# Fused token mixing, relative-position attention and routed expert feed-forward block

A Trainium2 kernel in raw Bass, and a series of changes to it. Each change is traced through the code, then its result is given.

The kernel runs 8 batch items as rounds. Each engine walks the same list from `schedule`, so that the attention part of item b overlaps the expert feed-forward of the item before it. PE makes every matrix product and transpose into the eight banks of `S`, ACT does exponentials and most copies out, DVE does normalisation, maxima, routing and accumulation, Pool does small sums and band windows, and SP issues most DMAs. One SBUF buffer `Z` is shared by many zones over the rounds: projections, their bf16 parts, `p_t`, attention outputs and staged weights. Skewed relative-position bands and split operands pass through DRAM buffers such as `d_parts`, `d_band_s` and `d_band_w`. Every ordering between engines is a counted semaphore, and `Signal.at(b, k)` gives the count for step k of round b.

## The inputs

The reference program's inputs, by name, type and shape:

~~~text
x: float32 [8, 64, 256, 4]
x_txt: int32 [8, 128]
L0_tok_Wq_w: float32 [64, 64]
L0_tok_Wq_b: float32 [64]
L0_tok_Wk_w: float32 [64, 64]
L0_tok_Wk_b: float32 [64]
L0_tok_Wv_w: float32 [64, 64]
L0_tok_Wv_b: float32 [64]
L0_tok_w_bias: float32 [256, 256]
L0_tok_out_w: float32 [256, 256]
L0_tok_out_b: float32 [256]
L0_tok_ln_g: float32 [256]
L0_tok_ln_b: float32 [256]
L0_tok_local_mask: bool [256, 256]
L0_txt_W_E: float32 [50257, 256]
L0_attn_Wq: float32 [256, 256]
L0_attn_bq: float32 [256]
L0_attn_Wk: float32 [256, 256]
L0_attn_bk: float32 [256]
L0_attn_Wv: float32 [256, 256]
L0_attn_bv: float32 [256]
L0_attn_Wo: float32 [256, 256]
L0_attn_bo: float32 [256]
L0_attn_emb_rel_k: float32 [1, 9, 16]
L0_attn_emb_rel_v: float32 [1, 9, 16]
L0_ffn_Wg: float32 [8, 256, 256]
L0_ffn_Wu: float32 [8, 256, 256]
L0_ffn_Wd: float32 [8, 256, 256]
L0_ffn_Wr: float32 [256, 8]
L0_ffn_temperature: float32 [1]
~~~

## The kernel

This version passes the check below. Parts that the changes do not touch are left out, as marked.

~~~python
from contextlib import ExitStack
import numpy as np
import concourse.bass as bass
from concourse import mybir
F32 = mybir.dt.float32
F32R = mybir.dt.float32r
BF16 = mybir.dt.bfloat16
I32 = mybir.dt.int32
U8 = mybir.dt.uint8
ALU = mybir.AluOpType
ACT = mybir.ActivationFunctionType
AX = mybir.AxisListType.X
P = 128
NB = 8
F, L, H = 64, 256, 4
E = H * F
KT = E // P
TXT = 128
T = L + TXT
TT = T // P
IT = L // P
AH, AD = 16, 16
WIN = 4
NJ = 2 * WIN + 1
NE = 8
FI = 256
FT = FI // P
SLOTS = 6
KST = SLOTS * AD
Q_PART = [0, 0, 1, 0, 2, 1]
K_PART = [0, 1, 0, 2, 0, 1]
BL = 32
WD_ = BL + 2 * WIN
ROW = WD_ * AH
BT = 64
WB = BT + 2 * WIN
ROWB = WB * AH
RJ = NJ * AH
BPITCH = BL * ROW + BL * AH
LEAD = 4096
BAND = LEAD + (T // BL) * BPITCH + 8192
PAD = WIN
TP = T + 2 * PAD
GRP = 4
PTS = 6
VC = AD + 1
EPS = 1e-5
ITEMS = AH * TT // 2
WINS = P // BL
N_LOADS = (9, 4, 13 + P // AD + NJ)
N_ZERO = 7
N_CONSTS = 8
FILL_MIX = [("residual", 0), ("mix_in", 0), ("turn_x2", 0), ("mix_sums", 0), ("router", 1), ("mix_out", 2),
            ("router_rest", 2), ("mix_norm", 3), ("norm_stats", 2), ("turn_norm", 2), ("project_qk", 2),
            ("project_rel", 1), ("project_v", 9)]
FILL_MAXIMA = [1] * 16 + [0] * 8
FILL_NEGATE = 3
FILL_OUT = [("turn_outputs", 2), ("turn_weights", 3), ("rel_values", 5), ("turn_attn", 0)]
R_DIST = 4
ZONE_LO = float(np.float32(0.5 - np.log(4.0 / 3.0)))
ZONE_HI = 0.5
CENTER = float(np.float32(1.0 / np.e))
class Signal:
    def __init__(self, sem, n, unit=1, first=0):
        self.sem, self.n, self.unit, self.first = sem, n, unit, first
    def at(self, b, k):
        return b * (self.n * self.unit) + k * self.unit + self.first
def fusion_block(nc, a, out):
    ctx = ExitStack()
    def sb(name, shape, dt=F32):
        return ctx.enter_context(nc.sbuf_tensor(name, shape, dt))
    def ps(name, shape, dt=F32):
        return ctx.enter_context(nc.psum_tensor(name, shape, dt))
    def sem(name):
        return ctx.enter_context(nc.semaphore(name))
    def sig(name, n, unit=1, first=0):
        return Signal(sem(name), n, unit, first)
    with ctx:
# ... lines 79 to 136 left out
        ZF = 8192
        Z = sb("scratch", [P, ZF])
        def zone(start, *dims, rows=P):
            n = int(np.prod(dims))
            v = Z[0:rows, start:start + n]
            names = "abcd"[:len(dims)]
            if len(dims) > 1:
                v = v.rearrange(f"p ({' '.join(names)}) -> p {' '.join(names)}",
                                **{c: d for c, d in zip(names[1:], dims[1:])})
            return v
        p_t = zone(0, PTS, TT, TP)[:, :, :, PAD:PAD + T]
        ek, ekv = zone(0, IT, E), zone(512, IT, E)
        eq, dd, y_t = zone(1024, KT, L), zone(1536, KT, L), zone(2048, KT, L)
        xn = zone(4928, TT, E)
        xn_t = zone(5696, KT, T)
        qf, kf = zone(2304, KT, T), zone(3072, KT, T)
        rest = zone(4928, KT, T)
        rel_log = zone(3840, TT, RJ)
        parts = [Z[:, at:at + KT * T // 2].bitcast(BF16).rearrange("p (m t) -> p m t", m=KT)
                 for at in range(0, 6 * KT * T // 2, KT * T // 2)]
        rel_w = zone(0, TT, RJ)
        rwt0, rwt1 = zone(512, T), zone(896, T, rows=RJ - P)
        attn, attn_t = zone(1280, TT, E), zone(4800, KT, T)
        rden = zone(2048, TT, AH)
        xn2 = zone(5600, TT, E)
        rt = [zone(6400 + 32 * i, TT, NE) for i in range(9)]
        rsum = zone(6700, TT)
        rpair = zone(6720, TT, NE, NE)
        rpair2 = zone(6920, TT, NE, NE)
        emb_k_rows = zone(7640, NJ)
        emb_v_rows0, emb_v_rows1 = zone(7656, AD), zone(7672, AD)
        staged_w = [zone(n * NE // 2 * KT * FI, NE // 2, KT, FI) for n in range(2)]
        rel_log_b = Z[:, 4272:4272 + TT * RJ // 2].bitcast(BF16).rearrange("p (i r) -> p i r", i=TT)
        BAND_AT = ZF - TT * ROWB // 2
        band_t = Z[:, BAND_AT:ZF].bitcast(BF16).rearrange("p (i w h) -> p i w h", i=TT, h=AH)
        S = ps("S", [P, 8, 512])
        O, G, U = S[:, 3], S[:, 6], S[:, 7]
        D = S[:, 4:6]
        d_parts = nc.dram_tensor("d_parts", [6, E, T], BF16, kind="Internal").ap()
        d_neg = nc.dram_tensor("d_neg", [2, 2, AH // 2, T], BF16, kind="Internal").ap()
        d_band_t = nc.dram_tensor("d_band_t", [T * ROWB], BF16, kind="Internal").ap()
        d_band_s = nc.dram_tensor("d_band_s", [BAND], F32, kind="Internal").ap()
        d_band_w = nc.dram_tensor("d_band_w", [BAND], F32, kind="Internal").ap()
        def dram(t, offset, *dims):
            return bass.AP(tensor=t.tensor, offset=offset, ap=[list(d) for d in dims])
        loaded = [sem(f"loaded{g}") for g in range(3)]
        gu_loaded = [sem(f"gu_loaded{n}") for n in range(4)]
        wd_loaded, zeroed = sem("wd_loaded"), sem("zeroed")
        zero_ready, ones_ready, psum_clear = sem("zero_ready"), sem("ones_ready"), sem("psum_clear")
        mask_float, wb_masked, ew_exp = sem("mask_float"), sem("wb_masked"), sem("ew_exp")
        ew_turned, ew_ready, resid_ready = sem("ew_turned"), sem("ew_ready"), sem("resid_ready")
# ... lines 188 to 232 left out
        R_STEPS = 24
# ... lines 234 to 248 left out
        def tiles_of(n):
            h = 2 * (n // 3)
            return (((h, 0), (h, 1)), ((h, 2), (h + 1, 2)), ((h + 1, 0), (h + 1, 1)))[n % 3]
        def schedule(attention, ffn):
# ... lines 253 to 256 left out
            def flush():
                while late:
                    steps.append(late.pop(0))
            def fill(n):
                for _ in range(min(n, len(left))):
                    unit = left.pop(0)
                    flush()
                    if owed and unit[0] == "down" and unit[2]:
                        steps.append(("negated", owed.pop()))
                    steps.append(unit)
                    if unit[0] in after:
                        late.append((after[unit[0]],) + unit[1:])
                        seen[unit[0]] += 1
            if not attention:
                steps += [("residual",), ("turn_x2",), ("router",)]
                fill(3)
                steps += [("router_rest",)]
                fill(len(left))
                flush()
                return steps + [("store",)]
            for name, n in FILL_MIX:
                if name not in LATE_STEPS or ffn:
                    steps.append((name,))
                fill(n)
                if name == "mix_out" and not ffn:
                    steps.append(("prepare",))
            if not ffn:
                steps.append(("weights",))
            for n in range(ITEMS):
                steps.append(("maxima", n))
                fill(FILL_MAXIMA[n])
                if n == ITEMS // 2 + 1:
                    flush()
                    steps.append(("negate", 0, dict(seen)))
                    owed.append(0)
            if not ffn:
                steps.append(("weights_ready",))
            flush()
            steps.append(("negate", 1, dict(seen)))
            owed[:] = [1]
            fill(FILL_NEGATE)
            flush()
            for n in range(ITEMS):
                steps.append(("attend", n, dict(seen)))
                g, at = divmod(n - 7, 6)
                if g >= 0 and at < TT:
                    steps.append(("values", g, at, dict(seen)))
# ... lines 304 to 315 left out
        LATE_STEPS = ("residual", "turn_x2", "router", "router_rest", "gate", "up", "down", "hidden",
                      "accumulate", "store")
        def rounds(engine, parts):
            def do(step, b, f):
                part = parts.get(step[0])
                if part is not None:
                    part(f if step[0] in LATE_STEPS else b, *step[1:])
# ... lines 323 to 329 left out
        def acc_of(parts):
            return TT * (parts // 2) + 2 * (parts % 2)
        def later(b):
            return not isinstance(b, int)
        block = ctx.enter_context(nc.Block())
        @block.sync
        def _(sp):
# ... lines 337 to 373 left out
            def load(g):
                assert len(groups[g]) == N_LOADS[g]
                with nc.allow_non_contiguous_dma(reason="small bias and embedding columns, once"):
                    for dst, src in groups[g]:
                        sp.dma_start(dst, src).then_inc(loaded[g], 16)
            load(0)
            def mix_in(b):
                if later(b):
                    sp.wait_ge(mix_pe.sem, mix_pe.at(b - 1, 7))
# ... lines 383 to 402 left out
            def prepare(b):
                sp.dma_start(w_d[:], a["L0_ffn_Wd"].rearrange("e (k p) n -> p e k n", p=P)
                             ).then_inc(wd_loaded, 16)
            def project_rel(b):
                if not later(b):
                    sp.wait_ge(zeroed, N_ZERO * 16)
                def part_out(n, done, k, out):
                    sp.wait_ge(done.sem, done.at(b, k))
                    sp.dma_start(d_parts[n].rearrange("(m p) t -> p m t", p=P), parts[n]
                                 ).then_inc(out.sem, 16)
                def stack(st, base, order):
                    for n in range(SLOTS):
                        sp.dma_start(
                            st[AD * n:AD * (n + 1)],
                            d_parts[base + order[n]].rearrange("(h d) t -> d h t", d=AD)
                        ).then_inc(stacked.sem, 16)
                part_out(0, proj_act, 3, q_out)
                part_out(1, split, 2, q_out)
                part_out(2, split, 3, q_out)
                part_out(3, proj_act, 9, k_out)
                sp.wait_ge(proj_act.sem, proj_act.at(b, 10))
                for c in range(P // BT):
                    sp.dma_start(
                        dram(d_band_t, c * BT * ROWB, (ROWB + AH, BT), (P * ROWB, TT), (1, RJ)),
                        rel_log_b[c * BT:(c + 1) * BT]).then_inc(rel_t_out.sem, 16)
                if later(b):
                    sp.wait_ge(sc_pe.sem, sc_pe.at(b - 1, ITEMS))
                sp.wait_ge(q_out.sem, q_out.at(b, 3))
                stack(q_st, 0, Q_PART)
                part_out(4, split, 5, k_out)
                part_out(5, split, 6, k_out)
                sp.wait_ge(rel_t_out.sem, rel_t_out.at(b, P // BT))
                sp.dma_start(band_t.rearrange("p i w h -> p i (w h)"),
                             dram(d_band_t, 0, (ROWB, P), (P * ROWB, TT), (1, ROWB))
                             ).then_inc(band_t_in.sem, 16)
                for i in range(TT):
                    sp.dma_start(
                        dram(d_band_s, LEAD + (i * P) * (ROW + AH) - WIN * ROW + WIN * AH,
                             (ROW + AH, P), (ROW, NJ), (1, AH)),
                        rel_log[:, i].rearrange("p (j h) -> p j h", j=NJ)).then_inc(rel_s_out.sem, 16)
                sp.wait_ge(k_out.sem, k_out.at(b, 3))
                stack(k_st, 3, K_PART)
                sp.wait_ge(rel_s_out.sem, rel_s_out.at(b, TT))
                if later(b):
                    sp.wait_ge(sc_add.sem, sc_add.at(b - 1, 4 * ITEMS))
                for c in range(P // BL):
                    sp.dma_start(
                        band_s[c * BL:(c + 1) * BL].rearrange("p i w h -> p i (w h)"),
                        dram(d_band_s, LEAD + c * BPITCH, (ROW, BL), (P // BL * BPITCH, TT), (1, ROW))
                    ).then_inc(band_s_in.sem, 16)
            def weights(b):
                sp.wait_ge(proj_pe.sem, proj_pe.at(b, 10))
                sp.wait_ge(consts, N_CONSTS)
                for n in range(4):
                    half = slice(n % 2 * NE // 2, (n % 2 + 1) * NE // 2)
                    if n >= 2:
                        sp.wait_ge(gu_low, n - 1)
                    sp.dma_start(staged_w[n % 2], a[("L0_ffn_Wg", "L0_ffn_Wu")[n // 2]][half].rearrange(
                        "e (k p) n -> p e k n", p=P)).then_inc(gu_loaded[n], 16)
            def negate(b, half, seen):
                sp.wait_ge(neg_act.sem, neg_act.at(b, half + 1))
                sp.wait_ge(neg_dve.sem, neg_dve.at(b, half + 1))
                sp.dma_start(d_neg[half].rearrange("i h t -> h i t"), neg_max[:]
                             ).then_inc(neg_out.sem, 16)
                sp.wait_ge(neg_out.sem, neg_out.at(b, half + 1))
                sp.dma_start(q_st[KST:KST + 2, half * AH // 2:(half + 1) * AH // 2], d_neg[half]
                             ).then_inc(neg_in[half].sem, 16)
# ... lines 470 to 483 left out
            def store(f):
                sp.wait_ge(acc_done.sem, acc_done.at(f, NE * TT))
                sp.dma_start(out[f].rearrange("(i p) e -> p i e", p=P), res[:]).then_inc(stored.sem, 16)
# ... lines 487 to 491 left out
        def _(pe):
            def turn(dst, src, rows=P):
                return pe.transpose(dst, src, ident[0:rows, 0:rows])
            pe.wait_ge(loaded[0], 16 * N_LOADS[0])
            pe.wait_ge(ew_exp, 1)
            for si in range(IT):
# ... lines 498 to 500 left out
                last.then_inc(ew_turned, 1)
            def mix_in(b):
                if not later(b):
                    pe.wait_ge(ones_ready, 1)
# ... lines 505 to 514 left out
                mm.then_inc(mix_pe.sem, 1)
            def mix_sums(b):
                if not later(b):
                    pe.wait_ge(psum_clear, 1)
# ... lines 519 to 529 left out
                mm.then_inc(mix_pe.sem, 1)
            def mix_out(b):
                if not later(b):
                    pe.wait_ge(loaded[1], 16 * N_LOADS[1])
                    pe.wait_ge(resid_ready, H)
                pe.wait_ge(mix_dve.sem, mix_dve.at(b, 5))
                for i in range(IT):
# ... lines 537 to 543 left out
                    mm.then_inc(mix_pe.sem, 1)
            def turned(src, ready, steps, done, b, bank=0):
                pe.wait_ge(ready.sem, ready.at(b, steps))
                for k in range(KT):
                    for i in range(TT):
                        last = turn(S[:, bank + k, i * P:(i + 1) * P], src[:, i, k * P:(k + 1) * P])
                    last.then_inc(done.sem, 1)
            def turn_norm(b):
                turned(xn, ln2, 3 * TT, xt_pe, b)
            banks = [S[:, 2], S[:, 0], S[:, 1], O]
            def project_qk(b):
                if not later(b):
                    pe.wait_ge(loaded[2], 16 * N_LOADS[2])
                    pe.wait_ge(consts, N_CONSTS)
                pe.wait_ge(xt_act.sem, xt_act.at(b, 2))
                for n, (w, m) in enumerate([(w_q, 0), (w_q, 1), (w_k, 0), (w_k, 1)]):
                    for k in range(KT):
                        mm = pe.matmul(banks[n][:, 0:T], w[:, k, m * P:(m + 1) * P], xn_t[:, k, :],
                                       start=(k == 0), stop=(k == KT - 1))
                    mm.then_inc(proj_pe.sem, 1)
            def project_rel(b):
                for i, copied in enumerate((2, 2, 4)):
                    pe.wait_ge(proj_act.sem, proj_act.at(b, copied))
                    for m in range(KT):
                        mm = pe.matmul(banks[i][:, 0:RJ], qf[:, m, i * P:(i + 1) * P],
                                       rel_k[:, m].rearrange("p j h -> p (j h)"),
                                       start=(m == 0), stop=(m == KT - 1))
                    mm.then_inc(proj_pe.sem, 1)
            def project_v(b):
                for i in range(TT):
                    pe.wait_ge(proj_act.sem, proj_act.at(b, 5 + i))
                    for k in range(KT):
                        mm = pe.matmul(banks[(3 + i) % 4][:, 0:E], xn_t[:, k, i * P:(i + 1) * P],
                                       w_v[:, k, :], start=(k == 0), stop=(k == KT - 1))
                    mm.then_inc(proj_pe.sem, 1)
            def maxima(b, n):
                if n == 0:
                    pe.wait_ge(stacked.sem, stacked.at(b, 2 * SLOTS))
                    pe.wait_ge(band_t_in.sem, band_t_in.at(b, 1))
                    pe.wait_ge(v_done.sem, v_done.at(b, TT))
                    pe.wait_ge(proj_act.sem, proj_act.at(b, 8))
                if n >= 2:
                    pe.wait_ge(max_done.sem, max_done.at(b, n - 1))
# ... lines 587 to 599 left out
            def weights_ready(b):
                pe.wait_ge(wd_loaded, 16)
                pe.wait_ge(gu_high, 4)
                pe.wait_ge(gu_low, 4)
            def negate(b, half, seen):
# ... lines 605 to 612 left out
                last.then_inc(neg_pe.sem, 1)
            def negated(b, half):
                pe.wait_ge(neg_dve.sem, neg_dve.at(b, half + 1))
            def attend(b, n, seen):
# ... lines 617 to 631 left out
            def values(b, g, i, seen):
# ... lines 633 to 643 left out
                if i == TT - 1:
                    mm.then_inc(pv_done.sem, 1)
            def turn_weights(b):
                pe.wait_ge(relw_in.sem, relw_in.at(b, TT))
                for i in range(TT):
                    last = turn(O[:, i * P:(i + 1) * P], rel_w[:, i, 0:P])
                last.then_inc(rw_pe.sem, 1)
                for i in range(TT):
                    last = turn(S[0:RJ - P, 0, i * P:(i + 1) * P], rel_w[:, i, P:RJ])
                last.then_inc(rw_pe.sem, 1)
            def turn_outputs(b):
                pe.wait_ge(o_copied.sem, o_copied.at(b, AH // GRP))
                for i in (1, 2):
                    for g in range(AH // GRP):
                        last = turn(S[:, i, g * P:(g + 1) * P], o_sb[:, g, i * P:(i + 1) * P])
                    last.then_inc(ot_pe.sem, 1)
            def rel_values(b):
                pe.wait_ge(rw_act.sem, rw_act.at(b, 2))
                for g in range(AH // GRP):
                    last = turn(S[:, 0, g * P:(g + 1) * P], o_sb[:, g, 0:P])
                last.then_inc(ot_pe.sem, 1)
                for n, i in enumerate((1, 2, 0)):
# ... lines 666 to 669 left out
                    pe.matmul(O[:, 0:E], rwt1[:, i * P:(i + 1) * P],
                              rel_v1[:].rearrange("p h d -> p (h d)"), start=False, stop=True
                              ).then_inc(or_pe.sem, 1)
            def turn_attn(b):
                turned(attn, att_dve, 3 * TT, at_pe, b)
            def residual(b):
                pe.wait_ge(at_act.sem, at_act.at(b, 2))
                pe.wait_ge(acc_done.sem, acc_done.at(b - 1, NE * TT))
                for i in range(TT):
                    dst = D[:, i // 2, (i % 2) * E:(i % 2 + 1) * E]
                    for k in range(KT):
                        mm = pe.matmul(dst, attn_t[:, k, i * P:(i + 1) * P], w_o[:, k, :],
                                       start=(k == 0), stop=(k == KT - 1))
                    mm.then_inc(wo_pe.sem, 1)
            def turn_x2(b):
                turned(xn2, ln3, 3 * TT, x2_pe, b, 6)
            def router(b):
                pe.wait_ge(x2_hi_done.sem, x2_hi_done.at(b, 2))
                pe.wait_ge(x2_lo_done.sem, x2_lo_done.at(b, 2))
# ... lines 689 to 708 left out
            def gate(f, n):
                hidden_tile(f, n, G, wg_hi, wg_lo, gate_pe, silu_done)
            def up(f, n):
                hidden_tile(f, n, U, wu_hi, wu_lo, up_pe, h_done)
# ... lines 713 to 733 left out
        def _(act):
            act.wait_ge(wb_masked, 1)
            nc.scalar.activation(zone(1024, IT, L), zone(0, IT, L), ACT.Exp).then_inc(ew_exp, 1)
            act.wait_ge(ew_turned, IT)
            nc.scalar.activation(ew_t[:], S[:, 0:IT, 0:L], ACT.Copy).then_inc(ew_ready, 1)
            def mix_in(b):
                for i in range(IT):
                    act.wait_ge(mix_pe.sem, mix_pe.at(b, i + 1))
                    nc.scalar.activation(ek[:, i].rearrange("p (h d) -> p h d", h=H),
                                         S[:, i].rearrange("p (h c) -> p h c", h=H)[:, :, 0:F],
                                         ACT.Exp).then_inc(mix_act.sem, 1)
                act.wait_ge(mix_pe.sem, mix_pe.at(b, 3))
                nc.scalar.activation(eq, S[:, 2].rearrange("p (m t) -> p m t", m=KT), ACT.Exp,
                                     scale=-1.0).then_inc(mix_act.sem, 1)
            def prepare(b):
                act.wait_ge(loaded[2], 16 * N_LOADS[2])
                nc.scalar.activation(bq4[:], bq4[:], ACT.Copy, scale=AD ** -0.5).then_inc(consts, 1)
                nc.scalar.activation(wr_hi[:], w_r[:], ACT.Copy).then_inc(wr_high, 1)
            def turn_norm(b):
                if not later(b):
                    act.wait_ge(consts, N_CONSTS)
                for k in range(KT):
                    act.wait_ge(xt_pe.sem, xt_pe.at(b, k + 1))
                    nc.scalar.activation(xn_t[:, k], S[:, k, 0:T], ACT.Copy).then_inc(xt_act.sem, 1)
            banks = [S[:, 2], S[:, 0], S[:, 1], O]
            def project_qk(b):
                for n in range(4):
                    act.wait_ge(proj_pe.sem, proj_pe.at(b, n + 1))
                    dst, bias, scale = (qf, bq4, AD ** -0.5) if n < 2 else (kf, bk1, 1.0)
                    nc.scalar.activation(dst[:, n % 2], banks[n][:, 0:T], ACT.Identity,
                                         bias=bias[:, n % 2:n % 2 + 1], scale=scale
                                         ).then_inc(proj_act.sem, 1)
                    if n == 1:
                        act.wait_ge(proj_act.sem, proj_act.at(b, 2))
                        nc.scalar.activation(parts[0], qf, ACT.Copy).then_inc(proj_act.sem, 1)
            def project_rel(b):
                for i in range(TT):
                    act.wait_ge(proj_pe.sem, proj_pe.at(b, 5 + i))
                    nc.scalar.activation(rel_log[:, i], banks[i][:, 0:RJ], ACT.Copy
                                         ).then_inc(proj_act.sem, 1)
                act.wait_ge(proj_act.sem, proj_act.at(b, 5))
                nc.scalar.activation(parts[3], kf, ACT.Copy).then_inc(proj_act.sem, 1)
                act.wait_ge(proj_act.sem, proj_act.at(b, 8))
                nc.scalar.activation(rel_log_b, rel_log, ACT.Copy).then_inc(proj_act.sem, 1)
            def weights(b):
                for n in range(4):
                    hi = (wg_hi, wu_hi)[n // 2]
                    act.wait_ge(gu_loaded[n], 16)
                    nc.scalar.activation(hi[:, n % 2 * NE // 2:(n % 2 + 1) * NE // 2], staged_w[n % 2],
                                         ACT.Copy).then_inc(gu_high, 1)
            def negate(b, half, seen):
                act.wait_ge(neg_pe.sem, neg_pe.at(b, half + 1))
                if half:
                    act.wait_ge(neg_out.sem, neg_out.at(b, 1))
                elif later(b):
                    act.wait_ge(neg_out.sem, neg_out.at(b - 1, 2))
                nc.scalar.activation(neg_max[:, 0], S[0:AH // 2, 5, 0:T], ACT.Copy, scale=-1.0
                                     ).then_inc(neg_act.sem, 1)
# ... lines 792 to 803 left out
            def copy(b, g):
                act.wait_ge(pv_done.sem, pv_done.at(b, g + 1))
                nc.scalar.activation(o_sb[:, g], S[:, 6 + g % 2, 0:T], ACT.Copy).then_inc(o_copied.sem, 1)
            def turn_weights(b):
                act.wait_ge(rw_pe.sem, rw_pe.at(b, 1))
                nc.scalar.activation(rwt0, O[:, 0:T], ACT.Copy).then_inc(rw_act.sem, 1)
                act.wait_ge(rw_pe.sem, rw_pe.at(b, 2))
                nc.scalar.activation(rwt1, S[0:RJ - P, 0, 0:T], ACT.Copy).then_inc(rw_act.sem, 1)
            def turn_attn(b):
                for k in range(KT):
                    act.wait_ge(at_pe.sem, at_pe.at(b, k + 1))
                    nc.scalar.activation(attn_t[:, k], S[:, k, 0:T], ACT.Copy).then_inc(at_act.sem, 1)
            def turn_x2(b):
                for k in range(KT):
                    act.wait_ge(x2_pe.sem, x2_pe.at(b, k + 1))
                    nc.scalar.activation(x2_hi[:, k], S[:, 6 + k, 0:T], ACT.Copy).then_inc(x2_hi_done.sem, 1)
            def router(b):
                act.wait_ge(r_pe.sem, r_pe.at(b, 1))
                nc.scalar.activation(rt[0], S[:, 5, 0:TT * NE].rearrange("p (i e) -> p i e", i=TT),
                                     ACT.Exp, scale=neg_temp[:]).then_inc(r_act.sem, 1)
                act.wait_ge(r_dve.sem, r_dve.at(b, R_DIST))
                nc.scalar.activation(rt[4], rt[3], ACT.Exp, scale=-1.0 / 0.1).then_inc(r_act.sem, 1)
                nc.scalar.activation(rt[5], rt[3], ACT.Exp, scale=-1.0 / 0.3).then_inc(r_act.sem, 1)
            def gate(f, n):
                act.wait_ge(gate_pe.sem, gate_pe.at(f, n + 1))
                if n:
                    act.wait_ge(h_done.sem, h_done.at(f, n))
                nc.scalar.activation(silu[:], G[:, 0:T], ACT.Silu).then_inc(silu_done.sem, 1)
# ... lines 832 to 836 left out
        def _(dve):
# ... lines 838 to 851 left out
            def stats(b, sg, k, src, tiles):
                for i in range(tiles):
                    dve.bn_stats(stat[:, i], src(i)).then_inc(sg.sem, 1)
                dve.wait_ge(sg.sem, sg.at(b, k + tiles))
                dve.memset(spare[:, 0:1], 0.0)
                for i in range(tiles):
                    dve.bn_aggr(mv[:, i], stat[:, i]).then_inc(sg.sem, 1)
            def norm(b, sg, rooted, src, dst, tiles):
                dve.wait_ge(rooted.sem, rooted.at(b, 2))
                for i in range(tiles):
                    dve.tensor_scalar(dst(i), src(i), mv[:, i, 0:1], rstd[:, i:i + 1], ALU.subtract,
                                      ALU.mult).then_inc(sg.sem, 1)
            def mix_in(b):
                for i in range(IT):
                    dve.wait_ge(mix_act.sem, mix_act.at(b, i + 1))
                    dve.tensor_tensor(ekv[:, i].rearrange("p (h d) -> p h d", h=H),
                                      ek[:, i].rearrange("p (h d) -> p h d", h=H),
                                      S[:, i].rearrange("p (h c) -> p h c", h=H)[:, :, F:2 * F],
                                      ALU.mult).then_inc(mix_dve.sem, 1)
            def mix_sums(b):
                dve.wait_ge(mix_act.sem, mix_act.at(b, 3))
                dve.wait_ge(mix_pe.sem, mix_pe.at(b, 4))
# ... lines 874 to 881 left out
            def mixed(i):
                return S[:, 1, i * E:(i + 1) * E]
            def mix_out(b):
                dve.wait_ge(mix_pe.sem, mix_pe.at(b, 7))
                stats(b, mix_dve, 5, mixed, IT)
            def mix_norm(b):
                norm(b, mix_dve, mix_root, mixed, lambda i: hid[:, i], IT)
            def prepare(b):
# ... lines 890 to 904 left out
                dve.tensor_copy(ident_b[:], ident[:]).then_inc(consts, 1)
            def norm_stats(b):
                dve.wait_ge(hid_ready.sem, hid_ready.at(b, 5))
                stats(b, ln2, 0, lambda i: hid[:, i], TT)
            def turn_norm(b):
                norm(b, ln2, ln2_root, lambda i: hid[:, i], lambda i: xn[:, i], TT)
            banks = [O, S[:, 2], S[:, 0]]
            def project_rel(b):
                for n, (src, p3) in enumerate(((qf, parts[0:3]), (kf, parts[3:6]))):
                    k = 3 * n
                    dve.wait_ge(proj_act.sem, proj_act.at(b, (3, 9)[n]))
                    if n:
                        dve.wait_ge(split.sem, split.at(b, k))
                    dve.tensor_tensor(rest, src, p3[0], ALU.subtract).then_inc(split.sem, 1)
                    dve.wait_ge(split.sem, split.at(b, k + 1))
                    dve.tensor_copy(p3[1], rest).then_inc(split.sem, 1)
                    dve.wait_ge(split.sem, split.at(b, k + 2))
                    dve.tensor_tensor(p3[2], rest, p3[1], ALU.subtract).then_inc(split.sem, 1)
            def project_v(b):
                for i in range(TT):
                    dve.wait_ge(proj_pe.sem, proj_pe.at(b, 8 + i))
                    dve.tensor_tensor(v_one[:, i, :, 0:AD],
                                      banks[i][:, 0:E].rearrange("p (h d) -> p h d", h=AH),
                                      bv_all[:].rearrange("p (h d) -> p h d", h=AH), ALU.add
                                      ).then_inc(v_done.sem, 1)
            def maxima(b, n):
                dve.wait_ge(max_pe.sem, max_pe.at(b, n + 1))
                (h, i), (h2, _) = tiles_of(n)
                dst = maxima_sb[:, i, h:h + 2] if h2 > h else maxima_sb[:, 0:2, h]
                c0 = 2 * (n % 2)
                dve.tensor_reduce(dst, S[:, c0:c0 + 2, PAD:PAD + T], AX, ALU.max).then_inc(max_done.sem, 1)
            def negate(b, half, seen):
                dve.wait_ge(neg_act.sem, neg_act.at(b, half + 1))
                dve.scalar_tensor_tensor(neg_max[:, 1], S[0:AH // 2, 5, 0:T], -1.0, neg_max[:, 0],
                                         ALU.mult, ALU.subtract).then_inc(neg_dve.sem, 1)
            def attend(b, n, seen):
# ... lines 941 to 944 left out
                for c in range(P // BL):
# ... lines 946 to 951 left out
                    dve.tensor_tensor(win, win, band, ALU.add).then_inc(sc_add.sem, 1)
            def rel_values(b):
                for n, i in enumerate((1, 2, 0)):
                    dve.wait_ge(or_pe.sem, or_pe.at(b, n + 1))
                    dve.wait_ge(ot_pe.sem, ot_pe.at(b, n + 1))
                    heads = S[:, i].rearrange("p (h d) -> p h d", h=AH)
                    dve.tensor_copy(attn[:, i], O[:, 0:E]).then_inc(att_dve.sem, 1)
                    dve.reciprocal(rden[:, i], heads[:, :, AD]).then_inc(att_dve.sem, 1)
                    dve.wait_ge(att_dve.sem, att_dve.at(b, 3 * n + 2))
                    av = attn[:, i].rearrange("p (h d) -> p h d", h=AH)
                    dve.tensor_tensor(av, av, heads[:, :, 0:AD], ALU.add).then_inc(att_mid.sem, 1)
                    dve.wait_ge(att_mid.sem, att_mid.at(b, n + 1))
                    dve.tensor_tensor(av, av, rden[:, i].unsqueeze(2).broadcast_to([P, AH, AD]), ALU.mult
                                      ).then_inc(att_dve.sem, 1)
            def residual(b):
                dve.wait_ge(stored.sem, stored.at(b - 1, 1))
                dve.wait_ge(hid_bo.sem, hid_bo.at(b, 1))
# ... lines 969 to 973 left out
                stats(b, ln3, 0, lambda i: res[:, i], TT)
            def turn_x2(b):
                norm(b, ln3, ln3_root, lambda i: res[:, i], lambda i: xn2[:, i], TT)
                for k in range(KT):
                    dve.wait_ge(x2_hi_done.sem, x2_hi_done.at(b, k + 1))
                    dve.tensor_tensor(x2_lo[:, k], S[:, 6 + k, 0:T], x2_hi[:, k].bitcast(F32), ALU.subtract
                                      ).then_inc(x2_lo_done.sem, 1)
            def stepper(b, k):
                def step(ins):
                    k[0] += 1
                    ins.then_inc(r_dve.sem, 1)
                    dve.wait_ge(r_dve.sem, r_dve.at(b, k[0]))
                return step
            ex, inh, zone_, dist, w, fb, rank, fbw = rt[0:8]
            def router(b):
                k = [0]
                step = stepper(b, k)
# ... lines 991 to 997 left out
                step(dve.scalar_tensor_tensor(zone_, inh, ZONE_LO, zone_, ALU.is_ge, ALU.mult))
            def router_rest(b):
                k = [R_DIST + 2]
                step = stepper(b, k)
                def each(x):
                    return x.unsqueeze(2).broadcast_to([P, TT, NE])
# ... lines 1004 to 1027 left out
            def hidden(f, n):
                dve.wait_ge(silu_done.sem, silu_done.at(f, n + 1))
                dve.wait_ge(up_pe.sem, up_pe.at(f, n + 1))
                if n >= 3:
                    dve.wait_ge(down_pe.sem, down_pe.at(f, 2 * ((n - 3) // FT + 1)))
                dve.tensor_tensor(hT[:, n % 3], silu[:], U[:, 0:T], ALU.mult).then_inc(h_done.sem, 1)
            def accumulate(f, e, part):
                dve.wait_ge(down_pe.sem, down_pe.at(f, 2 * e + part + 1))
                if e and part == 0:
                    dve.wait_ge(acc_done.sem, acc_done.at(f, TT * e))
                for i in ((0, 1), (2,))[part]:
                    dve.scalar_tensor_tensor(res[:, i], D[:, i // 2, (i % 2) * E:(i % 2 + 1) * E],
                                             wgt[:, i, e:e + 1], res[:, i], ALU.mult, ALU.add
                                             ).then_inc(acc_done.sem, 1)
            rounds(dve, {"mix_in": mix_in, "mix_sums": mix_sums, "mix_out": mix_out, "mix_norm": mix_norm,
                         "prepare": prepare, "norm_stats": norm_stats, "turn_norm": turn_norm,
                         "project_rel": project_rel, "project_v": project_v, "maxima": maxima,
                         "negate": negate, "attend": attend, "rel_values": rel_values, "residual": residual,
                         "turn_x2": turn_x2, "router": router, "router_rest": router_rest,
                         "hidden": hidden, "accumulate": accumulate})
        @block.gpsimd
        def _(pool):
            for n, (dst, value) in enumerate(((one, 1.0), (eps, EPS), (neg_half, -0.5),
                                              (root_e, float(E) ** 0.5))):
                nc.gpsimd.memset(dst[:], value).then_inc(pool_consts, 1)
            nc.gpsimd.memset(v_one[:], 1.0).then_inc(pool_consts, 1)
            nc.gpsimd.memset(Z[:, NE * KT * FI:4928], 0.0).then_inc(pool_consts, 1)
            pool.wait_ge(pool_consts, 6)
            nc.gpsimd.memset(k_st[KST:KST + 2], 1.0).then_inc(pool_consts, 1)
            pool.wait_ge(pool_consts, 7)
            def root(b, stats, steps, done, tiles):
                pool.wait_ge(stats.sem, stats.at(b, steps))
                nc.gpsimd.tensor_tensor(rstd[:, 0:tiles], mv[:, 0:tiles, 1], eps[:].broadcast_to([P, tiles]),
                                        ALU.add).then_inc(done.sem, 1)
                pool.wait_ge(done.sem, done.at(b, 1))
                nc.gpsimd.tensor_tensor(rstd[:, 0:tiles], rstd[:, 0:tiles],
                                        neg_half[:].broadcast_to([P, tiles]), ALU.pow
                                        ).then_inc(done.sem, 1)
            def mix_in(b):
                pool.wait_ge(idx_loaded.sem, idx_loaded.at(b, 1))
                if later(b):
                    pool.wait_ge(hid_ready.sem, hid_ready.at(b - 1, 5))
                nc.gpsimd.tensor_tensor(spare[:, 1:2], one[:], one[:], ALU.mult)
                pool.indirect_dma_start(txt_row[:], None, a["L0_txt_W_E"],
                                        bass.IndirectOffsetOnAxis(ap=txt_idx[:, 0:1], axis=0)
                                        ).then_inc(txt_loaded.sem, 16)
            def mix_sums(b):
                pool.wait_ge(txt_loaded.sem, txt_loaded.at(b, 1))
                if later(b):
                    pool.wait_ge(res_ready.sem, res_ready.at(b - 1, TT))
                nc.gpsimd.tensor_tensor(hid[:, IT], txt_row[:], root_e[:].broadcast_to([P, E]), ALU.mult
                                        ).then_inc(hid_ready.sem, 1)
            def mix_out(b):
                root(b, mix_dve, 5 + 2 * IT, mix_root, IT)
            def mix_norm(b):
                if not later(b):
                    pool.wait_ge(loaded[1], 16 * N_LOADS[1])
                for i in range(IT):
                    pool.wait_ge(mix_dve.sem, mix_dve.at(b, 5 + 2 * IT + 1 + i))
                    nc.gpsimd.tensor_tensor(hid[:, i], hid[:, i], ln_g[:], ALU.mult).then_inc(hid_ready.sem, 1)
                    pool.wait_ge(hid_ready.sem, hid_ready.at(b, 2 + 2 * i))
                    nc.gpsimd.tensor_tensor(hid[:, i], hid[:, i], ln_b[:], ALU.add).then_inc(hid_ready.sem, 1)
            def norm_stats(b):
                root(b, ln2, 2 * TT, ln2_root, TT)
            def project_rel(b):
                if not later(b):
                    pool.wait_ge(loaded[2], 16 * N_LOADS[2])
                pool.wait_ge(ln2.sem, ln2.at(b, 3 * TT))
                nc.gpsimd.tensor_tensor(hid[:], hid[:], bo_all[:].unsqueeze(1).broadcast_to([P, TT, E]),
                                        ALU.add).then_inc(hid_bo.sem, 1)
            def weights(b):
                for n in range(4):
                    hi, lo = ((wg_hi, wg_lo), (wu_hi, wu_lo))[n // 2]
                    half = slice(n % 2 * NE // 2, (n % 2 + 1) * NE // 2)
                    pool.wait_ge(gu_high, n + 1)
                    nc.gpsimd.tensor_tensor(lo[:, half], staged_w[n % 2], hi[:, half].bitcast(F32),
                                            ALU.subtract).then_inc(gu_low, 1)
                pool.wait_ge(gu_low, 4)
            def attend(b, n, seen):
                if n % 3 < 2:
                    return
                pair = n // 3
                if n == 2:
                    if later(b):
                        pool.wait_ge(win_out.sem, win_out.at(b - 1, 4))
                    else:
                        pool.wait_ge(zeroed, 16 * N_ZERO)
                pool.wait_ge(exp_done.sem, exp_done.at(b, n + 1))
                for c in range(P // BL):
                    rows = slice(c * BL, (c + 1) * BL)
                    if c or pair:
                        pool.wait_ge(win_done.sem, win_done.at(b, WINS * pair + c))
                    else:
                        pool.wait_ge(hid_bo.sem, hid_bo.at(b, 1))
                    slot = 2 * pair % PTS
                    win = bass.AP(tensor=Z, offset=Z[rows].offset + slot * TT * TP + PAD + c * BL - WIN,
# ... lines 1124 to 1127 left out
                    ).then_inc(win_done.sem, 1)
            def residual(b):
                root(b, ln3, 2 * TT, ln3_root, TT)
            rounds(pool, {"mix_in": mix_in, "mix_sums": mix_sums, "mix_out": mix_out,
                          "mix_norm": mix_norm, "norm_stats": norm_stats, "project_rel": project_rel,
                          "weights": weights, "attend": attend, "residual": residual})
_NAMES = ["x", "L0_tok_w_bias", "L0_tok_Wk_b", "L0_tok_Wv_b", "L0_tok_Wq_b", "L0_tok_out_w", "L0_tok_out_b",
# ... lines 1135 to 1137 left out
def kernel(**inputs):
# ... lines 1139 to 1148 left out
    data["head_of_row"] = (row[:, None, None] // AD + (P // AD) * np.arange(KT)[None, :, None]
                           == np.arange(AH)[None, None, :]).astype(np.float32)
# ... lines 1151 to 1155 left out
    for name, array in data.items():
        arrays[f"in_{name}"] = array
        aps[name] = nc.dram_tensor(f"in_{name}", array.shape, mybir.dt.from_np(array.dtype),
                                   kind="ExternalInput").ap()
    out = nc.dram_tensor("out_0", (NB, T, E), F32, kind="ExternalOutput").ap()
# ... lines 1161 to 1163 left out
~~~

## The check

Each version is built for the chip and then run in the instruction-level simulator with its race detector on. The run must end, and the outputs must be finite and agree with the reference within bounds. A version can fail by a data race (a PSUM bank conflict among them), a semaphore race, a deadlock, NaN or inf, wrong values, a read of memory that it has not written, or a refusal by the build. The simulator fills memory that was never written with NaN and refuses most reads of bytes that still belong to an earlier tile.

## Change 1, to the kernel above

~~~diff
--- before.py
+++ after.py
@@ -435,13 +435,13 @@
                 sp.dma_start(band_t.rearrange("p i w h -> p i (w h)"),
                              dram(d_band_t, 0, (ROWB, P), (P * ROWB, TT), (1, ROWB))
                              ).then_inc(band_t_in.sem, 16)
+                sp.wait_ge(k_out.sem, k_out.at(b, 3))
+                stack(k_st, 3, K_PART)
                 for i in range(TT):
                     sp.dma_start(
                         dram(d_band_s, LEAD + (i * P) * (ROW + AH) - WIN * ROW + WIN * AH,
                              (ROW + AH, P), (ROW, NJ), (1, AH)),
                         rel_log[:, i].rearrange("p (j h) -> p j h", j=NJ)).then_inc(rel_s_out.sem, 16)
-                sp.wait_ge(k_out.sem, k_out.at(b, 3))
-                stack(k_st, 3, K_PART)
                 sp.wait_ge(rel_s_out.sem, rel_s_out.at(b, TT))
                 if later(b):
                     sp.wait_ge(sc_add.sem, sc_add.at(b - 1, 4 * ITEMS))
@@ -571,7 +571,7 @@
                     mm.then_inc(proj_pe.sem, 1)
             def project_v(b):
                 for i in range(TT):
-                    pe.wait_ge(proj_act.sem, proj_act.at(b, 5 + i))
+                    pe.wait_ge(proj_act.sem, proj_act.at(b, (5, 7, 8)[i]))
                     for k in range(KT):
                         mm = pe.matmul(banks[(3 + i) % 4][:, 0:E], xn_t[:, k, i * P:(i + 1) * P],
                                        w_v[:, k, :], start=(k == 0), stop=(k == KT - 1))
~~~

The change issues the `k_st` stacking DMAs ahead of the `rel_log` stores to `d_band_s`, and makes the PE's `project_v` wait for `proj_act` counts 5, 7 and 8. Two things are to be checked: whether each `project_v` matmul starts only after the last read of its PSUM bank, and whether `rel_log` stays unchanged until the later `rel_s_out` DMAs have read it.

`project_v` writes `banks[(3 + i) % 4]`: O for tile 0, `S[:, 2]` for tile 1, `S[:, 0]` for tile 2. ACT raises `proj_act` to 5 when it has read O for `kf[:, 1]`, to 6 after reading `S[:, 2]` for `rel_log[:, 0]`, and to 7 after reading `S[:, 0]` for `rel_log[:, 1]`. Waits of 5, 7 and 8 cover all three reads. The wait ahead of count 8 is for `proj_pe` 7, which PE makes in `project_rel`, ahead of `project_v`, so the wait can be met.

`rel_log` is columns 3840 to 4272 of `Z`. SP still reaches its stores after the wait for `proj_act` 10, and the moved stacking waits only for three `k_out` stores already issued. The next writers are `staged_w[1]`, columns 2048 to 4096, and the exponentials that fill `p_t` in `attend`. SP issues `weights` after `sp.wait_ge(rel_s_out.sem, rel_s_out.at(b, TT))`. ACT's second `negate` waits for `neg_out.at(b, 1)`, posted by a DMA that SP issues behind the same wait, and every `attend` comes after it. Both overwrites follow the three reads.

Verdict: it passes the check.

Result: the version passed the check.

## Change 2, to the kernel above

~~~diff
--- before.py
+++ after.py
@@ -156,8 +156,8 @@
                  for at in range(0, 6 * KT * T // 2, KT * T // 2)]
         rel_w = zone(0, TT, RJ)
         rwt0, rwt1 = zone(512, T), zone(896, T, rows=RJ - P)
-        attn, attn_t = zone(1280, TT, E), zone(4800, KT, T)
-        rden = zone(2048, TT, AH)
+        attn, rden = zone(5568, TT, E), zone(6336, TT, AH)
+        attn_t = zone(4800, KT, T)
         xn2 = zone(5600, TT, E)
         rt = [zone(6400 + 32 * i, TT, NE) for i in range(9)]
         rsum = zone(6700, TT)
@@ -172,6 +172,7 @@
         S = ps("S", [P, 8, 512])
         O, G, U = S[:, 3], S[:, 6], S[:, 7]
         D = S[:, 4:6]
+        REL_TILES = ((0, S[:, 0, 0:E]), (1, S[:, 2, 0:E]), (2, O[:, 0:E]))
         d_parts = nc.dram_tensor("d_parts", [6, E, T], BF16, kind="Internal").ap()
         d_neg = nc.dram_tensor("d_neg", [2, 2, AH // 2, T], BF16, kind="Internal").ap()
         d_band_t = nc.dram_tensor("d_band_t", [T * ROWB], BF16, kind="Internal").ap()
~~~

The change moves `attn` and `rden` to columns 5568 to 6384 of `Z`, leaves `attn_t` in place, and defines a tuple `REL_TILES`. Two things are to be checked: whether every read of `p_t` in those columns ends before `rel_values` writes `attn` and `rden`, and whether `turn_attn` has read `attn` before `xn2`, `xn` or `xn_t` is written over it.

A slot of `p_t` is `TT * TP` = 1176 columns, so 5568 to 6384 lie in slots 4 and 5. For the value products, ACT's `copy` waits for `pv_done` of all 4 groups, `turn_outputs` for `o_copied.at(b, AH // GRP)`, and DVE's `rel_values` for the `ot_pe` that follows. Pool's windows read slot 4 onward in pairs 2 and 5. Pair 6's first window waits for `win_done` 24, all windows of pairs 0 to 5, and reads from column 0, where `rel_w` is loaded. The race-free kernel keeps that load behind this read, and the `or_pe` wait descends from `relw_in` through `rw_pe` and `rw_act`. Both readers have ended.

`xn2` spans 5600 to 6368, `xn` 4928 to 5696, `xn_t` 5696 to 6464. ACT's `turn_attn` waits for both `at_pe` counts. In the next attention round DVE's `mix_in` waits for a `mix_act` that ACT posts after that, and it precedes `turn_x2` and `turn_norm`. In the last round `xn2` is normalised from `res`, which takes in the product of `attn_t`, the copied transposes. Each overwrite follows the reads.

Verdict: it passes the check.

Result: the version passed the check.

## Change 3, to the kernel above

~~~diff
--- before.py
+++ after.py
@@ -1051,10 +1051,9 @@
                                               (root_e, float(E) ** 0.5))):
                 nc.gpsimd.memset(dst[:], value).then_inc(pool_consts, 1)
             nc.gpsimd.memset(v_one[:], 1.0).then_inc(pool_consts, 1)
-            nc.gpsimd.memset(Z[:, NE * KT * FI:4928], 0.0).then_inc(pool_consts, 1)
+            pool.wait_ge(pool_consts, 5)
+            nc.gpsimd.memset(k_st[KST:KST + 2], 1.0).then_inc(pool_consts, 1)
             pool.wait_ge(pool_consts, 6)
-            nc.gpsimd.memset(k_st[KST:KST + 2], 1.0).then_inc(pool_consts, 1)
-            pool.wait_ge(pool_consts, 7)
             def root(b, stats, steps, done, tiles):
                 pool.wait_ge(stats.sem, stats.at(b, steps))
                 nc.gpsimd.tensor_tensor(rstd[:, 0:tiles], mv[:, 0:tiles, 1], eps[:].broadcast_to([P, tiles]),
~~~

The change removes the Pool memset of `Z[:, NE * KT * FI:4928]` and lowers the two following `pool_consts` waits by one. Two things are to be checked: whether every element of that range, the pad columns of `p_t` included, is written before it is read, and whether every wait on `pool_consts` in the kernel can be met by six increments and still covers its data.

A row of `p_t` is `TP` = 392 columns, and the view `[PAD:PAD + T]` leaves 4 pad columns at each end. Slot 4 starts at 4 * 3 * 392 = 4704, so its first pad is columns 4704 to 4707. The zones filled earlier in the first round stop short on both sides: `staged_w` ends at 4096, `rel_log` at 4272 and `rel_log_b` at 4488, while `xn` and `rest` begin at 4928. `attn_t` begins at 4800. The removed memset covered 4096 to 4928, hence this pad and the last pad of slot 3, columns 4700 to 4703, which the windows of pair 1 may already reach.

Pool's `attend` places `win` at `slot * TT * TP + PAD + c * BL - WIN`. For pair 2, `slot` is 4, and with c = 0 the window starts at 4704, inside the pad. Its wait for `exp_done` covers the exponentials only.

On `pool_consts`, four constants, `v_one` and the `k_st` rows make 6 increments. The printed waits of 5 and 6 stand behind 5 and 6 memsets and are met. So the kernel gets as far as the band windows, and in the first round a window reads columns of `Z` that were never written.

Verdict: it reads memory that it has not written, or goes out of bounds.

Result: the version read memory that it had not written, or went out of bounds.

~~~text
RuntimeError: Attempt to read data for sbuf tensor scratch (id: 64) accessed memory that's partially uninitialized
~~~

## Change 4, to the kernel above

~~~diff
--- before.py
+++ after.py
@@ -771,7 +771,6 @@
                     act.wait_ge(proj_pe.sem, proj_pe.at(b, 5 + i))
                     nc.scalar.activation(rel_log[:, i], banks[i][:, 0:RJ], ACT.Copy
                                          ).then_inc(proj_act.sem, 1)
-                act.wait_ge(proj_act.sem, proj_act.at(b, 5))
                 nc.scalar.activation(parts[3], kf, ACT.Copy).then_inc(proj_act.sem, 1)
                 act.wait_ge(proj_act.sem, proj_act.at(b, 8))
                 nc.scalar.activation(rel_log_b, rel_log, ACT.Copy).then_inc(proj_act.sem, 1)
~~~

The change removes ACT's wait for `proj_act` count 5 ahead of the activation that copies `kf` into `parts[3]`. Two things are to be checked: whether the remaining waits order both writes of `kf`, `kf[:, 1]` included, before that copy reads them, and whether `proj_act` count 9 still tells `part_out` and the DVE split that `parts[3]` is complete.

ACT raises `proj_act` to 4 with `kf[:, 0]` and to 5 with `kf[:, 1]`, then to 6, 7 and 8 with the three `rel_log` tiles. Ahead of `nc.scalar.activation(parts[3], kf, ACT.Copy)` the remaining ACT waits in `project_qk` and `project_rel` are `proj_act` 2 and `proj_pe` 1 to 7. PE makes `proj_pe` 7 after its own wait for `proj_act` 4, the last entry of `(2, 2, 4)`. The highest count proved on this path is therefore 4.

That covers `kf[:, 0]`. The write of `kf[:, 1]`, columns 3456 to 3840 of `Z`, is count 5 and no wait on the path includes it, while the copy reads 3072 to 3840. Issue in one ACT queue does not close the gap: the Trainium skill's page on VectorE says that AWS's compiler treats a same-engine read after write as needing a semaphore, and reports a stale read of a ScalarE accumulator output too. The copy races with that write.

Count 9 is still the copy's own increment, 5 + 3 + 1, so `part_out(3, proj_act, 9, k_out)` and the DVE split wait for its end. What they receive was read from an unordered `kf[:, 1]`.

Verdict: it fails with a data race.

Result: the version failed with a data race.

~~~text
RaceCondition: Single-core race (core 0)
READ(scratch) without proper synchronization with prior op WRITE(scratch) which is Activation instruction #14, but this READ is only synchronized with Activation instructions through #13.
Prior Instruction I-2061 : ACT Activation wait:S[proj_pe]>=4 out=[dt.float32@scratch_set+3456:[[8192, 128], [1, 384]]] in=[dt.float32@S_set+1536:[[4096, 128], [1, 384]], dt.float32@bk1_set+1:[[2, 128], [1, 1]], 1, 0] func=ActivationFunctionType.Identity  update:S[proj_act]++1
Current Instruction I-2068 : ACT Activation out=[dt.bfloat16@scratch_set+2304:[[16384, 128], [1, 768]]] in=[dt.float32@scratch_set+3072:[[8192, 128], [1, 768]], 0, 1, 0] func=ActivationFunctionType.Copy  update:S[proj_act]++1
~~~

## Change 5, to the kernel above

~~~diff
--- before.py
+++ after.py
@@ -419,18 +419,18 @@
                 part_out(0, proj_act, 3, q_out)
                 part_out(1, split, 2, q_out)
                 part_out(2, split, 3, q_out)
-                part_out(3, proj_act, 9, k_out)
+                part_out(3, proj_act, 6, k_out)
                 sp.wait_ge(proj_act.sem, proj_act.at(b, 10))
                 for c in range(P // BT):
                     sp.dma_start(
                         dram(d_band_t, c * BT * ROWB, (ROWB + AH, BT), (P * ROWB, TT), (1, RJ)),
                         rel_log_b[c * BT:(c + 1) * BT]).then_inc(rel_t_out.sem, 16)
+                part_out(4, split, 5, k_out)
+                part_out(5, split, 6, k_out)
                 if later(b):
                     sp.wait_ge(sc_pe.sem, sc_pe.at(b - 1, ITEMS))
                 sp.wait_ge(q_out.sem, q_out.at(b, 3))
                 stack(q_st, 0, Q_PART)
-                part_out(4, split, 5, k_out)
-                part_out(5, split, 6, k_out)
                 sp.wait_ge(rel_t_out.sem, rel_t_out.at(b, P // BT))
                 sp.dma_start(band_t.rearrange("p i w h -> p i (w h)"),
                              dram(d_band_t, 0, (ROWB, P), (P * ROWB, TT), (1, ROWB))
~~~

The change lowers the `proj_act` count awaited before storing `parts[3]` from 9 to 6, and issues the stores of `parts[4]` and `parts[5]` before the `sc_pe` wait and the `q_st` stacking. Two things are to be checked: whether `parts[3]` is fully written at `proj_act` count 6, and whether the previous round's `k_st` stacking has read `d_parts` before the moved stores overwrite it.

ACT's `proj_act` counts 1 to 5 come from `qf`, `parts[0]` and `kf`, and counts 6, 7 and 8 from the three `rel_log` tiles. The copy of `kf` into `parts[3]` makes count 9. Counts 7 and 8 first wait for `proj_pe` 6 and 7, and the copy is issued after them. `part_out(3, proj_act, 6, k_out)` therefore releases SP's DMA as soon as `rel_log[:, 0]` has been written. The waits before it on SP, `split` 2 and 3, rest on `proj_act` 3, and the wait for `proj_act` 10 stands behind the DMA. The DMA reads columns 1152 to 1536 of `Z` while the copy that fills them is three increments away, so the two race.

For the moved stores, the previous round's `k_st` stacking posts `stacked`, and PE's `maxima` in that round waits for all 12. PE makes the new round's `proj_pe` after that wait. `split` 5 and 6 need `proj_act` 9, which needs `proj_pe` 7, so `d_parts[4]` and `d_parts[5]` are overwritten only after being read. The early store of `parts[3]` remains the fault.

Verdict: it fails with a data race.

Result: the version failed with a data race.

~~~text
RaceCondition: Single-core race (core 0)
READ(scratch) without proper synchronization with prior op WRITE(scratch) which is Activation instruction #18, but this READ is only synchronized with Activation instructions through #15. The current op is SDMA packets on HWDGE queue of SP (qSPDynamicHW) engines 0,1,2,3,4,5,6,7,8,9,10,11,12,13,14,15 (#56 on engine 0).
Prior Instruction I-2069 : ACT Activation wait:S[proj_act]>=5 out=[dt.bfloat16@scratch_set+2304:[[16384, 128], [1, 768]]] in=[dt.float32@scratch_set+3072:[[8192, 128], [1, 768]], 0, 1, 0] func=ActivationFunctionType.Copy  update:S[proj_act]++1
[cut]
~~~
